# Feed-forward start-up: four slots for early weight rows, and a second buffer so the third token tile starts sooner

A Trainium2 kernel in raw Bass, reviewed for correctness before it was run.

## The reference

~~~python
import numpy as np
import jax
import jax.numpy as jnp
def _softmax(x, axis=-1):
    return jax.nn.softmax(x, axis=axis)
def _gelu(x):
    return jax.nn.gelu(x, approximate=True)
def _silu(x):
    return jax.nn.silu(x)
def _sigmoid(x):
    return jax.nn.sigmoid(x)
def _layernorm(x, axis=-1, eps=1e-05):
    m = jnp.mean(x, axis=axis, keepdims=True)
    v = jnp.var(x, axis=axis, keepdims=True)
    return (x - m) / jnp.sqrt(v + eps)
def _scatter_add(tgt, idx, src, axis=0):
    return tgt.at[idx].add(src)
def _segment_sum(src, seg, n):
    return jax.ops.segment_sum(src, seg, n)
kernel_name = 'mk_perceiver_d1_seqx_r2_d7e19f'
def setup_inputs(seed: int=0):
    np.random.seed(seed)
    _w = jnp.asarray
    def _rec_inputs():
        import jax
        import jax.numpy as jnp
        _rk = jax.random.key(seed)
        x = -7.109e-05 + 0.9999 * jax.random.normal(jax.random.fold_in(_rk, 1), (64, 32, 2048), jnp.float32)
        _lenS = 32 - jax.random.randint(jax.random.fold_in(_rk, 7), (64,), 0, max(1, 32 // 4) + 1, jnp.int32)
        _lenS2 = 257 - jax.random.randint(jax.random.fold_in(_rk, 8), (64,), 0, max(1, 257 // 4) + 1, jnp.int32)
        _ctx_4096P = jax.random.normal(jax.random.fold_in(_rk, 11), (64, 16, 2048), jnp.float32)
        _ctx_4096c = jax.random.dirichlet(jax.random.fold_in(_rk, 511), 0.3 * jnp.ones((16,), jnp.float32), (64, 257))
        _ctx_4096t = jnp.einsum('bsk,bkd->bsd', _ctx_4096c, _ctx_4096P)
        _ctx_4096t = _ctx_4096t * jax.lax.rsqrt(jnp.mean(jnp.square(_ctx_4096t)) + 1e-12) * 0.953939
        ctx_4096 = -0.00010331 + 0.999899 * (_ctx_4096t + 0.3 * jax.random.normal(jax.random.fold_in(_rk, 611), (64, 257, 2048), jnp.float32))
        return (x, ctx_4096)
    x, ctx_4096 = _rec_inputs()
    def _L0_xattn_setup():
        import jax, jax.numpy as jnp
        import numpy as np
        key = jax.random.key(seed)
        k1, k2 = jax.random.split(key)
        B, Lq, Lk, D = (16, 512, 1024, 2048)
        query = jax.random.normal(k1, (B, Lq, D), dtype=jnp.float32)
        key_t = jax.random.normal(k2, (B, Lk, D), dtype=jnp.float32)
        return {'query': query, 'key': key_t}
    _L0_xattn_all = _L0_xattn_setup()
    _L0_xattn_in = {k: v for k, v in _L0_xattn_all.items() if k in ()}
    del _L0_xattn_all
    def _L0_attn_setup():
        import jax, jax.numpy as jnp
        import numpy as np
        EMB_DIM = 2048
        N_HEADS = 32
        QKV_DIM = EMB_DIM // N_HEADS
        B, S = (4, 2048)
        key = jax.random.key(seed)
        ks = jax.random.split(key, 7)
        std = 1.0 / np.sqrt(EMB_DIM)
        x = jax.random.normal(ks[0], (B, S, EMB_DIM), dtype=jnp.float32)
        Wq = jax.random.normal(ks[1], (EMB_DIM, QKV_DIM, N_HEADS), dtype=jnp.float32) * std
        bq = jnp.zeros((QKV_DIM, N_HEADS), dtype=jnp.float32)
        Wk = jax.random.normal(ks[2], (EMB_DIM, QKV_DIM, 1), dtype=jnp.float32) * std
        bk = jnp.zeros((QKV_DIM, 1), dtype=jnp.float32)
        Wv = jax.random.normal(ks[3], (EMB_DIM, QKV_DIM, 1), dtype=jnp.float32) * std
        bv = jnp.zeros((QKV_DIM, 1), dtype=jnp.float32)
        return {'x': x, 'Wq': Wq, 'bq': bq, 'Wk': Wk, 'bk': bk, 'Wv': Wv, 'bv': bv}
    _L0_attn_all = _L0_attn_setup()
    _L0_attn_in = {k: v for k, v in _L0_attn_all.items() if k in ('Wq', 'bq', 'Wk', 'bk', 'Wv', 'bv')}
    del _L0_attn_all
    def _L0_ffn_setup():
        import jax, jax.numpy as jnp
        import numpy as np
        OUT, IN, GROUP = (2048, 2048, 32)
        NGROUPS = OUT * IN // GROUP
        key = jax.random.key(seed)
        k1, k2, k3, k4 = jax.random.split(key, 4)
        x = jax.random.normal(k1, (4, 1024, IN), dtype=jnp.float32)
        weight_q3 = jax.random.randint(k2, (NGROUPS, GROUP), 0, 8, dtype=jnp.int32)
        ranges = jnp.sort(jax.random.normal(k3, (NGROUPS, 2), dtype=jnp.float32), axis=-1)
        weight_ranges = ranges.astype(jnp.float16)
        bias = jax.random.normal(k4, (OUT,), dtype=jnp.float16)
        return {'x': x, 'weight_q3': weight_q3, 'weight_ranges': weight_ranges, 'bias': bias}
    _L0_ffn_all = _L0_ffn_setup()
    _L0_ffn_in = {k: v for k, v in _L0_ffn_all.items() if k in ('weight_q3', 'weight_ranges', 'bias')}
    del _L0_ffn_all
    return {'x': x, 'ctx_4096': ctx_4096, 'L0_attn_Wq': _L0_attn_in['Wq'], 'L0_attn_bq': _L0_attn_in['bq'], 'L0_attn_Wk': _L0_attn_in['Wk'], 'L0_attn_bk': _L0_attn_in['bk'], 'L0_attn_Wv': _L0_attn_in['Wv'], 'L0_attn_bv': _L0_attn_in['bv'], 'L0_ffn_weight_q3': _L0_ffn_in['weight_q3'], 'L0_ffn_weight_ranges': _L0_ffn_in['weight_ranges'], 'L0_ffn_bias': _L0_ffn_in['bias']}
def reference(x, ctx_4096, L0_attn_Wq, L0_attn_bq, L0_attn_Wk, L0_attn_bk, L0_attn_Wv, L0_attn_bv, L0_ffn_weight_q3, L0_ffn_weight_ranges, L0_ffn_bias):
    import jax
    import jax.numpy as jnp
    def _L0_xattn_ref(query, key):
        import jax, jax.numpy as jnp
        import numpy as np
        a = jnp.einsum('bqd,bkd->bqk', query, key)
        e = jax.nn.softmax(a, axis=-1)
        c = jnp.einsum('bqk,bkd->bqd', e, key)
        return c
    def _L0_attn_ref(x, Wq, bq, Wk, bk, Wv, bv):
        import jax, jax.numpy as jnp
        import numpy as np
        EMB_DIM = 2048
        N_HEADS = 32
        QKV_DIM = EMB_DIM // N_HEADS
        B, S = (4, 2048)
        q = jnp.einsum('bsD,Ddh->bsdh', x, Wq) + bq
        k = (jnp.einsum('bsD,Ddh->bsdh', x, Wk) + bk)[..., 0]
        v = (jnp.einsum('bsD,Ddh->bsdh', x, Wv) + bv)[..., 0]
        qkv_dim = q.shape[-2]
        n_heads = q.shape[-1]
        scale = 1.0 / jnp.sqrt(jnp.asarray(qkv_dim, dtype=q.dtype))
        scores = jnp.einsum('bsdh,bse->bsde', q, k) * scale
        p = jax.nn.softmax(scores, axis=-1)
        o = jnp.einsum('bsde,bse->bsd', p, v)
        out = jnp.broadcast_to(o[..., None], o.shape + (n_heads,))
        return out.reshape(x.shape[:-1] + (qkv_dim * n_heads,))
    def _L0_ffn_ref(x, weight_q3, weight_ranges, bias):
        import jax, jax.numpy as jnp
        import numpy as np
        OUT, IN, GROUP = (2048, 2048, 32)
        NGROUPS = OUT * IN // GROUP
        r = weight_ranges.astype(jnp.float32)
        x_min = r[:, 0:1]
        x_max = r[:, 1:2]
        w = weight_q3.astype(jnp.float32) / 7.0 * (x_max - x_min) + x_min
        w = w.reshape(OUT, IN)
        out = jnp.einsum('bsi,oi->bso', x, w) + bias.astype(jnp.float32)
        return out
    x = x + _L0_xattn_ref(_layernorm(x, axis=-1), ctx_4096)
    x = x + _L0_attn_ref(_layernorm(x, axis=-1), L0_attn_Wq, L0_attn_bq, L0_attn_Wk, L0_attn_bk, L0_attn_Wv, L0_attn_bv)
    x = x + _L0_ffn_ref(_layernorm(x, axis=-1), L0_ffn_weight_q3, L0_ffn_weight_ranges, L0_ffn_bias)
    return x
_drawn_inputs = setup_inputs
def setup_inputs(seed=0):
    import zlib
    import numpy as np
    out = dict(_drawn_inputs(seed))
    spreads = {'L0_attn_bq': (0.0, 0.1), 'L0_attn_bk': (0.0, 0.1), 'L0_attn_bv': (0.0, 0.1)}
    factors = {}
    for name, (base, spread) in spreads.items():
        noise = np.random.default_rng([zlib.crc32(name.encode()), seed]).standard_normal(out[name].shape)
        drawn = base * np.exp(spread * noise) if base else spread * noise
        out[name] = jnp.asarray(drawn.astype(out[name].dtype))
    for name, factor in factors.items():
        out[name] = (out[name] * factor).astype(out[name].dtype)
    return out
~~~

## The kernel before

This version passed the check below.

Parts that the change does not touch are left out, as marked.

~~~python
from contextlib import ExitStack
import concourse.bass as bass
from concourse import mybir
F32 = mybir.dt.float32
F16 = mybir.dt.float16
BF16 = mybir.dt.bfloat16
I32 = mybir.dt.int32
NS = 4
LEVELS = 7.0
ALU = mybir.AluOpType
ACT = mybir.ActivationFunctionType
AX = mybir.AxisListType
P = 128
EPS = 1e-5
LO = 2048.0
class Shared:
    def __init__(self, xa, x2, last, w_nat, xb, w_low_last, prod, w_high_last, xn1T, step_of, least_of, rng,
                 qkv, top, den, num, rden, o, q_rows, ranges, rng_loaded, rows_loaded, range_step, ranges_ready,
                 scaled, w_ready):
        self.xa, self.x2 = xa, x2
        self.last, self.w_nat = last, w_nat
        self.xb, self.w_low_last = xb, w_low_last
        self.prod, self.w_high_last = prod, w_high_last
        self.xn1T, self.step_of, self.least_of, self.rng = xn1T, step_of, least_of, rng
        self.qkv, self.top, self.den, self.num, self.rden, self.o = qkv, top, den, num, rden, o
        self.q_rows, self.ranges = q_rows, ranges
        self.rng_loaded, self.rows_loaded = rng_loaded, rows_loaded
        self.range_step, self.ranges_ready = range_step, ranges_ready
        self.scaled, self.w_ready = scaled, w_ready
def wait(eng, sem, value):
    if isinstance(value, int) and value <= 0:
        return
    eng.wait_ge(sem, value)
# ... lines 34 to 46 left out
def build(nc, x, ctx_kv, Wq, bq, Wk, bk, Wv, bv, q3, ranges, bias, out):
    B, Q, D = x.shape
    K = ctx_kv.shape[1]
    DH, H = Wq.shape[1], Wq.shape[2]
    NB = P // Q
    NT = B // NB
    DC = D // P
    KC = K // P
    DB = D // 512
    CPB = 512 // P
    NW = 3 * DH
    GROUP = q3.shape[1]
    G = D // GROUP
# ... lines 60 to 62 left out
    x2_dram = nc.dram_tensor("x2_scratch", (B * Q, D), F32).ap()
    with ExitStack() as ctx:
        def sb(name, shape, dt):
            return ctx.enter_context(nc.sbuf_tensor(name, shape, dt))
        def sem(name):
            return ctx.enter_context(nc.semaphore(name))
# ... lines 69 to 71 left out
        OT = D // P
        xa = sb("xa", [P, 2, D], F32)
        last = sb("last", [P, 2, D], F32)
        xb = sb("xb", [P, 2, D], F32)
        prod = sb("prod", [P, 2 * D], F32)
        xn1T = sb("xn1T", [P, DC, P], F32)
        steps = xn1T[:].rearrange("p c n -> p (c n)")
        shared = Shared(
            xa=xa, x2=xa,
            last=last, w_nat=last,
            xb=xb, w_low_last=xb[:].rearrange("p a d -> p (a d)").bitcast(F16)
                               .rearrange("p (c n) -> p c n", n=512),
            prod=prod[:].rearrange("p (s q k) -> p s q k", s=NS, k=DH),
            w_high_last=prod[:].bitcast(F16).rearrange("p (c n) -> p c n", n=512),
            xn1T=xn1T,
            step_of=steps[:, 0:OT * G].rearrange("p (t g) -> p t g", g=G),
            least_of=steps[:, OT * G:2 * OT * G].rearrange("p (t g) -> p t g", g=G),
            rng=xa[:, 0, :].bitcast(F16)[:, 0:OT * G * 2].rearrange("p (t g r) -> p t g r", g=G, r=2),
            qkv=sb("qkv", [P, 2, 3 * DH], F32),
            top=sb("top", [P, 2, DH], F32),
            den=sb("den", [P, DH], F32),
            num=sb("num", [P, DH], F32),
            rden=sb("rden", [P, DH], F32),
            o=sb("o", [P, DH], F32),
            q_rows=q3.rearrange("(t p g) r -> t p (g r)", p=P, g=G),
            ranges=ranges.rearrange("(t p g) r -> p t g r", p=P, g=G),
            rng_loaded=sem("rng_loaded"),
            rows_loaded=[sem(f"rows_loaded{n}") for n in range(2)],
            range_step=sem("range_step"),
            ranges_ready=sem("ranges_ready"),
            scaled=sem("scaled"),
            w_ready=sem("w_ready"))
        attention(nc, ident, consts, consts_ready, x_tok, ctx_kv, Wq, bq, Wk, bk, Wv, bv, x2_dram, shared,
                  NT, NB, Q, D, DC, KC, DB, CPB, DH, H, NW, GROUP, G)
        feed_forward(nc, ident, consts, x2_dram, bias, out_tok, shared, NT, D, DC, DB, CPB, DH, H, GROUP, G)
def scale_rows(nc, dve, w, t, GROUP, G):
    dve.wait_ge(w.rows_loaded[t % 2], 16 * (t // 2 + 1))
    nc.vector.tensor_tensor(w.w_nat[:, t % 2, :].rearrange("p (g r) -> p g r", r=GROUP),
                            w.w_nat[:, t % 2, :].bitcast(I32).rearrange("p (g r) -> p g r", r=GROUP),
                            w.step_of[:, t, :].unsqueeze(2).broadcast_to((P, G, GROUP)),
                            ALU.mult).then_inc(w.scaled, 1)
def add_least(nc, pool, w, t, GROUP, G):
    pool.wait_ge(w.scaled, t + 1)
    rows = w.w_nat[:, t % 2, :].rearrange("p (g r) -> p g r", r=GROUP)
    nc.gpsimd.tensor_tensor(rows, rows, w.least_of[:, t, :].unsqueeze(2).broadcast_to((P, G, GROUP)),
                            ALU.add).then_inc(w.w_ready, 1)
def norm_factors(nc, pool, link, stats, factors, consts):
    v, y, a, r, nb = (factors[:, n:n + 1] for n in range(5))
    minus_half, eps, three_halves, minus_one = (consts[:, n:n + 1] for n in range(4))
    link(nc.gpsimd.tensor_tensor(v, stats[:, 1:2], eps, ALU.add))
    link(nc.gpsimd.tensor_tensor(y, v, minus_half, ALU.pow))
    link(nc.gpsimd.tensor_tensor(a, y, y, ALU.mult))
    link(nc.gpsimd.tensor_tensor(a, a, v, ALU.mult))
    link(nc.gpsimd.tensor_tensor(a, a, minus_half, ALU.mult))
    link(nc.gpsimd.tensor_tensor(a, a, three_halves, ALU.add))
    link(nc.gpsimd.tensor_tensor(r, y, a, ALU.mult))
    link(nc.gpsimd.tensor_tensor(a, stats[:, 0:1], r, ALU.mult))
    return nc.gpsimd.tensor_tensor(nb, a, minus_one, ALU.mult)
NORM_LINKS = 8
NORM_CONSTS = (-0.5, EPS, 1.5, -1.0)
CONSTS_READY = 6
def attention(nc, ident, consts, consts_ready, x_tok, ctx_kv, Wq, bq, Wk, bk, Wv, bv, x2_dram, shared,
              NT, NB, Q, D, DC, KC, DB, CPB, DH, H, NW, GROUP, G):
    SCALE = float(DH) ** -0.5
    DS = DH // NS
    K0 = KC * P
    WRING = 3
    XN2_PAIR = 4
    PROJECT_AT = 8
    PV_ORDER = tuple(range(1, DB)) + (0,)
    EXP_AFTER = (1, 3, 5, 7)
    W_EARLY = 3
    with ExitStack() as ctx:
        def sb(name, shape, dt=F32):
            return ctx.enter_context(nc.sbuf_tensor(name, shape, dt))
        def psum(name, shape):
            return ctx.enter_context(nc.psum_tensor(name, shape, F32))
        def sem(name):
            return ctx.enter_context(nc.semaphore(name))
# ... lines 151 to 248 left out
        def _(sp):
            def load_x(i, p, freed=0):
                row0 = at(sp, i * P)
                wait(sp, residual_ready, freed)
                sp.dma_start(xa[:, p, :], x_tok[bass.ds(row0, P), :]).then_inc(x_loaded[p], 16)
            def load_last(i, p):
                batch = [at(sp, i * NB + b) for b in range(NB)]
# ... lines 256 to 277 left out
            def store_x2(m, p):
                row0 = at(sp, m * P)
                wait(sp, x2_ready, m + 1)
                sp.dma_start(x2_dram[bass.ds(row0, P), :], xb[:, p, :]).then_inc(x2_stored[p], 16)
            load_x(0, 0)
            load_first(0, 0)
# ... lines 284 to 298 left out
            sp.wait_ge(residual_ready, NT - 1)
            sp.dma_start(shared.rng, shared.ranges).then_inc(shared.rng_loaded, 16)
            sp.dma_start(last[:, 0, :].bitcast(I32), shared.q_rows[0]).then_inc(shared.rows_loaded[0], 16)
            sp.wait_ge(residual_ready, NT)
            sp.dma_start(last[:, 1, :].bitcast(I32), shared.q_rows[1]).then_inc(shared.rows_loaded[1], 16)
            for p in range(2):
                sp.wait_ge(x2_stored[p], 16 * (NT // 2 - 1))
        @block.tensor
        def _(pe):
            def turn(n, s, blocks):
                wait(pe, bank_emptied[s], n - 1)
                for j, block_in in enumerate(blocks):
                    mm = nc.tensor.transpose(bank[s][:, j * P:(j + 1) * P], block_in, ident[:])
                mm.then_inc(bank_full[s], 1)
            def turn_tokens(n, source):
                for u in range(4):
                    turn(n, u, [source[:, (4 * u + j) * P:(4 * u + j + 1) * P] for j in range(4)])
# ... lines 316 to 387 left out
        def _(act):
# ... lines 389 to 394 left out
            def exp_slice(m, s):
                act.wait_ge(prod_ready, m * NS + (s + 1))
                nc.scalar.activation(prod[:, s], prod[:, s], ACT.Exp, scale=SCALE).then_inc(exp_ready, 1)
            def empty_chunk(i, c):
                wait(act, chunk_scored, i * DC + (c - 3))
# ... lines 400 to 430 left out
        def _(dve):
            def stats1(i, p):
                dve.wait_ge(x_loaded[p], landed(i, p))
                wait(dve, factors1_ready, i)
                for d in range(DB):
                    nc.vector.bn_stats(bn1[:, d], xa[:, p, d * 512:(d + 1) * 512]).then_inc(bn1_step, 1)
                dve.wait_ge(bn1_step, (i + 1) * DB)
                pass_by(dve, dve_passed)
                nc.vector.bn_aggr(mv1[:], bn1[:].rearrange("p d s -> p (d s)")).then_inc(stats1_ready, 1)
            def normalise(i, factors_ready, xn_ready, target, source, factors):
                dve.wait_ge(factors_ready, i + 1)
                nc.vector.tensor_scalar(target, source, factors[:, 3:4], factors[:, 4:5], ALU.mult,
                                        ALU.add).then_inc(xn_ready, 1)
            def qkv_out(i, p):
                q, k = qkv[:, p, 0:DH], qkv[:, p, DH:2 * DH]
                dve.wait_ge(qkv_done, i)
                nc.vector.tensor_tensor(qkv[:, p], qkv_sums[:, 0:NW], bias_qkv[:], ALU.add).then_inc(qkv_read, 1)
                dve.wait_ge(qkv_read, i)
                nc.vector.tensor_reduce(kext[:, 0:1], k, AX.X, ALU.max).then_inc(ext_step, 1)
                nc.vector.tensor_reduce(kext[:, 1:2], k, AX.X, ALU.min).then_inc(ext_step, 1)
                dve.wait_ge(ext_step, i * 2)
                nc.vector.tensor_scalar(qlow[:], q, kext[:, 1:2], None, ALU.mult).then_inc(top_step, 1)
                dve.wait_ge(top_step, i)
                nc.vector.scalar_tensor_tensor(top[:, p], q, kext[:, 0:1], qlow[:],
                                               ALU.mult, ALU.max).then_inc(top_ready, 1)
            def sum_probs(m, s):
                dve.wait_ge(exp_ready, m * NS + (s + 1))
                nc.vector.tensor_reduce(den[:, s * DS:(s + 1) * DS], prod[:, s], AX.X,
                                        ALU.add).then_inc(den_ready, 1)
            def sum_weighted(m, s):
                dve.wait_ge(weighted_ready, m * NS + (s + 1))
                nc.vector.tensor_reduce(num[:, s * DS:(s + 1) * DS], prod[:, s], AX.X,
                                        ALU.add).then_inc(num_ready, 1)
            def finish_self(m):
                dve.wait_ge(den_ready, m * NS + NS)
                nc.vector.reciprocal(rden[:], den[:]).then_inc(rden_step, 1)
                dve.wait_ge(rden_step, m + 1)
                dve.wait_ge(num_ready, m * NS + NS)
                nc.vector.tensor_tensor(o[:], num[:], rden[:], ALU.mult).then_inc(o_ready, 1)
            def sum_heads(c):
                dve.wait_ge(w_loaded[c % WRING], 16 * (c // WRING + 1))
                nc.vector.tensor_reduce(wqkv[:, c, 0:DH],
                                        wstage[c % WRING].rearrange("p (d h) -> p d h", h=H),
                                        AX.X, ALU.add).then_inc(w_summed, 1)
            def score_last(i, p):
                dve.wait_ge(last_loaded[p], i * (8 * NB) + (16 - 8 * p) * NB)
# ... lines 477 to 480 left out
            def tile(i, p):
# ... lines 482 to 500 left out
                if more:
                    dve.wait_ge(bank_full[3], xn2_use(i) if late(i, 1) else xn1_use(i))
                    dve.wait_ge(last_scored, i + 1)
                    normalise(i + 1, factors1_ready, xn1_ready, xn[:], xa[:, 1 - p, :], nf1)
# ... lines 505 to 513 left out
                nc.vector.tensor_scalar(row[:, 1:2], row[:, 0:1], s_last[:, p:p + 1], -1.0, ALU.max,
                                        ALU.mult).then_inc(negmax_ready, 1)
                dve.wait_ge(probs_ready, (i + 1) * 2)
                link(nc.vector.tensor_tensor(row[:, 4:5], row[:, 2:3], row[:, 3:4], ALU.add))
# ... lines 518 to 521 left out
                nc.vector.scalar_tensor_tensor(xb[:, p, :], last[:, p, :], row[:, 6:7], xa[:, p, :], ALU.mult,
                                               ALU.add).then_inc(residual_ready, 1)
                if isinstance(i, int) and i == 1:
                    qkv_out(i, 0)
                dve.wait_ge(residual_ready, i + 1)
                wait(dve, factors2_ready, i)
                for n, d in enumerate(PV_ORDER):
                    part = xb[:, p, d * 512:(d + 1) * 512]
                    dve.wait_ge(pv_filled, i * DB + (n + 1))
                    nc.vector.scalar_tensor_tensor(part, pvb[n % 2][:], row[:, 5:6], part, ALU.mult,
                                                   ALU.add).then_inc(pv_emptied, 1)
                    dve.wait_ge(pv_emptied, i * DB + (n + 1))
                    nc.vector.bn_stats(bn2[:, d], part).then_inc(bn2_step, 1)
                dve.wait_ge(bn2_step, (i + 1) * DB)
                pass_by(dve, dve_passed)
                nc.vector.bn_aggr(mv2[:], bn2[:].rearrange("p d s -> p (d s)")).then_inc(stats2_ready, 1)
                if isinstance(i, int) and i == NT - 1:
# ... lines 539 to 541 left out
                    nc.vector.tensor_scalar(shared.least_of, shared.rng[:, :, :, 0], LO, None,
                                            ALU.mult).then_inc(shared.ranges_ready, 1)
                    dve.wait_ge(shared.range_step, 1)
                    nc.vector.tensor_scalar(shared.step_of, shared.step_of, LO / LEVELS, None,
                                            ALU.mult).then_inc(shared.ranges_ready, 1)
                if more:
                    dve.wait_ge(bank_full[3], xn1_use(i + 1))
                if isinstance(i, int) and i == 0:
                    score_last(1, 1)
                dve.wait_ge(last_scored, i + 2 if more else NT)
                normalise(i, factors2_ready, xn2_ready, xn[:], xb[:, p, :], nf2)
            stats1(0, 0)
# ... lines 554 to 556 left out
            nc.vector.tensor_reduce(bias_qkv[:, 0:DH], xb[:, 0, :].rearrange("p (d h) -> p d h", h=H), AX.X,
                                    ALU.add).then_inc(bias_step, 1)
            dve.wait_ge(bias_step, 1)
            tiles(dve, tile)
# ... lines 561 to 570 left out
        def _(pool):
            def factors(i, step, mv, nf, stats_ready, factors_ready, xn_ready):
                link = chain(pool, step, i * NORM_LINKS)
                pool.wait_ge(stats_ready, i + 1)
                wait(pool, xn_ready, i)
                norm_factors(nc, pool, link, mv, nf, consts).then_inc(factors_ready, 1)
            def product(m, p, s):
                n = m * NS + (s + 1)
                S = prod[:, s]
                nc.gpsimd.tensor_tensor(S, qkv[:, p, s * DS:(s + 1) * DS].unsqueeze(2).broadcast_to((P, DS, DH)),
                                        qkv[:, p, DH:2 * DH].unsqueeze(1).broadcast_to((P, DS, DH)),
                                        ALU.mult).then_inc(outer_step, 1)
                pool.wait_ge(outer_step, n)
                nc.gpsimd.tensor_tensor(S, S, top[:, p, s * DS:(s + 1) * DS].unsqueeze(2)
                                        .broadcast_to((P, DS, DH)), ALU.subtract).then_inc(prod_ready, 1)
            def weigh(m, p, s):
                pool.wait_ge(den_ready, m * NS + (s + 1))
                S = prod[:, s]
                nc.gpsimd.tensor_tensor(S, S, qkv[:, p, 2 * DH:3 * DH].unsqueeze(1).broadcast_to((P, DS, DH)),
                                        ALU.mult).then_inc(weighted_ready, 1)
            def products(m, p, slices):
                pool.wait_ge(top_ready, m + 1)
                for s in slices:
                    product(m, p, s)
            def add_self(m, p):
                pool.wait_ge(o_ready, m + 1)
                rows = xb[:, p, :].rearrange("p (d h) -> p d h", h=H)
                nc.gpsimd.tensor_tensor(rows, rows,
                                        o[:].unsqueeze(2).broadcast_to((P, DH, H)),
                                        ALU.add).then_inc(x2_ready, 1)
            def tile(i, p):
                for s in range(NS):
# ... lines 603 to 607 left out
                factors(i, norm2_step, mv2, nf2, stats2_ready, factors2_ready, xn2_ready)
            nc.gpsimd.memset(ident[:], 0.0).then_inc(consts_ready, 1)
            for n, value in enumerate(NORM_CONSTS):
                nc.gpsimd.memset(consts[:, n:n + 1], value).then_inc(consts_ready, 1)
            pool.wait_ge(consts_ready, CONSTS_READY - 1)
            nc.gpsimd.affine_select(out=ident[:], in_=ident[:], compare_op=ALU.not_equal, fill=1.0, base=0,
# ... lines 614 to 647 left out
def feed_forward(nc, ident, consts, x2_dram, bias, out_tok, shared, NT, D, DC, DB, CPB, DH, H, GROUP, G):
    SCALE = float(DH) ** -0.5
    DS = DH // NS
    SELF_ADDS = (5, 10)
    SELF_PRODUCTS = (5, 6, 7, 8)
    SELF_EXPS = (5, 6, 7, 8)
    SELF_SUMS = {5: (0,), 6: (1,), 7: (2,), 8: (3,), 9: (4, 5, 6, 7)}
    SELF_WEIGHS = {9: (0, 1, 2, 3)}
    SELF_FINISH = 9
    SELF_STORES = (7, 12)
    OT = D // P
    with ExitStack() as ctx:
        def sb(name, shape, dt=F32):
            return ctx.enter_context(nc.sbuf_tensor(name, shape, dt))
        def sem(name):
            return ctx.enter_context(nc.semaphore(name))
        w_high = [sb(f"w_high{d}", [P, DC, 512], F16)[:] for d in range(DB - 1)] + [shared.w_high_last]
        w_low = [sb(f"w_low{d}", [P, DC, 512], F16)[:] for d in range(DB - 1)] + [shared.w_low_last]
        bias_row = sb("bias_row", [P, D], F16)
        xn3 = sb("xn3", [P, D])
        w_nat, x2 = shared.w_nat, shared.x2
        xb, qkv, top, prod = shared.xb, shared.qkv, shared.top, shared.prod
        den, num, rden, o = shared.den, shared.num, shared.rden, shared.o
        x_high = sb("x_high", [P, 2, DC, P], F16)
        x_low = sb("x_low", [P, 2, DC, P], F16)
        x_small = sb("x_small", [P, 2, DC, P], F16)
        bn3 = sb("bn3", [P, DB, 6])
        mv3 = sb("mv3", [P, 2])
        nf3 = sb("nf3", [P, 5])
        bank = [ctx.enter_context(nc.psum_tensor(f"turned{n}", [P, 512], F32)) for n in range(4)]
        y = [ctx.enter_context(nc.psum_tensor(f"y{n}", [P, 512], F32)) for n in range(DB)]
# ... lines 679 to 704 left out
        TPB = CPB
# ... lines 706 to 713 left out
        def landed(i, p):
            return i * 8 + (16 - 8 * p)
        def rows_use(t):
            return t + 1 if t < TPB else t + 3
        def token_use(i):
            return TPB + 1 + i if isinstance(i, int) and i < 2 else i + (OT + 1)
        block = ctx.enter_context(nc.Block())
        @block.sync
        def _(sp):
            def load_x2(i, p, freed=None):
                row0 = at(sp, i * P)
                if freed is not None:
                    sp.wait_ge(*freed)
                sp.dma_start(x2[:, p, :], x2_dram[bass.ds(row0, P), :]).then_inc(x2_loaded[p], 16)
            def store(i, p, count):
                row0 = at(sp, i * P)
                sp.wait_ge(y_emptied, count)
                sp.dma_start(out_tok[bass.ds(row0, P), :], x2[:, p, :]).then_inc(out_stored[p], 16)
            def load_rows(t):
                sp.wait_ge(turned_full[3], rows_use(t - 2))
                sp.dma_start(w_nat[:, t % 2, :].bitcast(I32), shared.q_rows[t]
                             ).then_inc(shared.rows_loaded[t % 2], 16)
            def store_self(m, p):
                sp.wait_ge(self_added, p + 1)
                sp.dma_start(x2_dram[m * P:(m + 1) * P, :], xb[:, p, :]).then_inc(self_stored, 16)
            for p in range(2):
                load_x2(p, p)
            sp.dma_start(bias_row[:], bias.unsqueeze(0).broadcast_to((P, D))).then_inc(bias_loaded, 16)
            for t in range(2, OT):
                load_rows(t)
                if t == SELF_STORES[0]:
                    store_self(NT - 2, 0)
                if t == SELF_STORES[1]:
                    store_self(NT - 1, 1)
            store(0, 0, 2 * DB - 1)
            load_x2(2, 0, freed=(out_stored[0], 16))
            def tile(i, p):
                store(i - 1, 1 - p, i * DB)
                if more(i):
                    load_x2(i + 1, 1 - p, freed=(out_stored[1 - p], landed(i - 1, 1 - p)))
            tiles(sp, tile)
            store(NT - 1, 1, NT * DB)
            for p in range(2):
                sp.wait_ge(out_stored[p], 16 * (NT // 2))
        @block.tensor
        def _(pe):
            def turn(n, s, blocks):
                wait(pe, turned_emptied[s], n - 1)
                for j, block_in in enumerate(blocks):
                    mm = nc.tensor.transpose(bank[s][:, j * P:(j + 1) * P], block_in, ident[:])
                mm.then_inc(turned_full[s], 1)
            def turn_tokens(i):
                pe.wait_ge(xn3_ready, i + 1)
                for u in range(4):
                    turn(token_use(i), u, [xn3[:, (4 * u + j) * P:(4 * u + j + 1) * P] for j in range(4)])
            def turn_rows(t):
                pe.wait_ge(shared.w_ready, t + 1)
                for u in range(4):
                    turn(rows_use(t), u, [w_nat[:, t % 2, (4 * u + j) * P:(4 * u + j + 1) * P] for j in range(4)])
            def product(p, d, bank_of, filled):
                wait(pe, y_emptied, filled - (DB - 1))
                for c in range(DC):
                    nc.tensor.matmul(y[bank_of][:], x_high[:, p, c, :], w_high[d][:, c, :],
                                     start=(c == 0), stop=False)
                    nc.tensor.matmul(y[bank_of][:], x_low[:, p, c, :], w_high[d][:, c, :],
                                     start=False, stop=False)
                    mm = nc.tensor.matmul(y[bank_of][:], x_small[:, p, c, :], w_low[d][:, c, :],
                                          start=False, stop=(c == DC - 1))
                mm.then_inc(y_filled, 1)
            for t in range(TPB):
                turn_rows(t)
            turn_tokens(0)
            turn_tokens(1)
            for d in range(DB):
                for u in range(4):
                    pe.wait_ge(turned_emptied[u], rows_use(TPB * (d + 1) - 1))
                for p in range(2):
                    pe.wait_ge(small_ready, p + 1)
                    product(p, d, (2 * d + p) % DB, 2 * d + p)
                    if d + 1 < DB:
                        turn_rows(TPB * (d + 1) + 2 * p)
                        turn_rows(TPB * (d + 1) + 2 * p + 1)
            turn_tokens(2)
            def tile(i, p):
                pe.wait_ge(small_ready, i + 1)
                for d in range(DB):
                    if d == 2 and more(i):
                        turn_tokens(i + 1)
                    product(p, d, d, i * DB + d)
            tiles(pe, tile)
        @block.scalar
        def _(act):
            def token_high(i, p):
                for u in range(4):
                    act.wait_ge(turned_full[u], token_use(i))
                    nc.scalar.copy(x_high[:, p, 4 * u:4 * u + 4, :].rearrange("p c n -> p (c n)"),
                                   bank[u][:]).then_inc(high_ready, 1)
            def rows_high(t):
                if t == OT - TPB:
                    act.wait_ge(self_totals, NS)
                for u in range(4):
                    act.wait_ge(turned_full[u], rows_use(t))
                    nc.scalar.activation(w_high[t // TPB][:, 4 * u:4 * u + 4, (t % TPB) * P:(t % TPB + 1) * P],
                                         bank[u][:].rearrange("p (c n) -> p c n", n=P), ACT.Copy,
# ... lines 818 to 822 left out
            for t in range(TPB, OT):
                rows_high(t)
                if t in SELF_EXPS:
                    s = SELF_EXPS.index(t)
                    act.wait_ge(self_products, s + 1)
                    nc.scalar.activation(prod[:, s], prod[:, s], ACT.Exp, scale=SCALE).then_inc(self_exps, 1)
            token_high(2, 0)
            def tile(i, p):
                if more(i):
                    token_high(i + 1, 1 - p)
            tiles(act, tile)
        @block.vector
        def _(dve):
            def stats(i, p):
                dve.wait_ge(x2_loaded[p], landed(i, p))
                wait(dve, factors3_ready, i)
                for d in range(DB):
                    nc.vector.bn_stats(bn3[:, d], x2[:, p, d * 512:(d + 1) * 512]).then_inc(bn3_step, 1)
                dve.wait_ge(bn3_step, (i + 1) * DB)
                pass_by(dve, dve_passed3)
                nc.vector.bn_aggr(mv3[:], bn3[:].rearrange("p d s -> p (d s)")).then_inc(stats3_ready, 1)
            def normalise(i, p):
                dve.wait_ge(factors3_ready, i + 1)
                if late(i, 1):
                    dve.wait_ge(turned_full[3], token_use(i - 1) if isinstance(i, int) else i + OT)
                nc.vector.tensor_scalar(xn3[:], x2[:, p, :], nf3[:, 3:4], nf3[:, 4:5], ALU.mult,
                                        ALU.add).then_inc(xn3_ready, 1)
            def token_low(i, p):
                for u in range(4):
                    dve.wait_ge(high_ready, 4 * (token_use(i) - 1) + u + 1 if isinstance(i, int)
                                else i * 4 + (4 * OT + u + 1))
                    part = slice(4 * u, 4 * u + 4)
                    nc.vector.tensor_tensor(x_low[:, p, part, :].rearrange("p c n -> p (c n)"), bank[u][:],
                                            x_high[:, p, part, :].rearrange("p c n -> p (c n)"),
                                            ALU.subtract).then_inc(turned_emptied[u], 1)
                nc.vector.tensor_scalar(x_small[:, p], x_high[:, p], 1.0 / LO, None,
                                        ALU.mult).then_inc(small_ready, 1)
            def rows_low(t):
                if t == OT - TPB:
                    dve.wait_ge(self_stored, 32)
                for u in range(4):
                    part = (slice(None), slice(4 * u, 4 * u + 4), slice((t % TPB) * P, (t % TPB + 1) * P))
                    dve.wait_ge(high_ready, 4 * (rows_use(t) - 1) + u + 1)
                    nc.vector.scalar_tensor_tensor(w_low[t // TPB][part], w_high[t // TPB][part], -LO,
                                                   bank[u][:].rearrange("p (c n) -> p c n", n=P),
                                                   ALU.mult, ALU.add).then_inc(turned_emptied[u], 1)
            def add_residual(p, d, bank_of, filled):
                dve.wait_ge(y_filled, filled)
                part = x2[:, p, d * 512:(d + 1) * 512]
                nc.vector.tensor_tensor(part, y[bank_of][:], part, ALU.add).then_inc(y_emptied, 1)
            def sum_self(s):
                if s < NS:
                    dve.wait_ge(self_exps, s + 1)
                    nc.vector.tensor_reduce(den[:, s * DS:(s + 1) * DS], prod[:, s], AX.X,
                                            ALU.add).then_inc(self_summed, 1)
                else:
                    s -= NS
                    dve.wait_ge(self_weighted, s + 1)
                    nc.vector.tensor_reduce(num[:, s * DS:(s + 1) * DS], prod[:, s], AX.X,
                                            ALU.add).then_inc(self_totals, 1)
            def finish_self():
                dve.wait_ge(self_summed, NS)
                nc.vector.reciprocal(rden[:], den[:]).then_inc(self_rden, 1)
                dve.wait_ge(self_rden, 1)
                dve.wait_ge(self_totals, NS)
                dve.wait_ge(self_added, 1)
                nc.vector.tensor_tensor(o[:], num[:], rden[:], ALU.mult).then_inc(self_ready, 1)
            for t in range(TPB):
                if t > 0:
                    scale_rows(nc, dve, shared, t + 1, GROUP, G)
                rows_low(t)
                if t < 2:
                    stats(t, t)
                    if t == 0:
                        normalise(0, 0)
            token_low(0, 0)
            normalise(1, 1)
            token_low(1, 1)
            for d in range(DB):
                for p in range(2):
                    if d + 1 < DB:
                        for t in (TPB * (d + 1) + 2 * p, TPB * (d + 1) + 2 * p + 1):
                            if t + 1 < OT:
                                scale_rows(nc, dve, shared, t + 1, GROUP, G)
                            rows_low(t)
                            for s in SELF_SUMS.get(t, ()):
                                sum_self(s)
                            if t == SELF_FINISH:
                                finish_self()
                    if d == 0:
                        dve.wait_ge(biased, p + 1)
                    add_residual(p, d, (2 * d + p) % DB, 2 * d + p + 1)
            stats(2, 0)
            normalise(2, 0)
            token_low(2, 0)
            def tile(i, p):
                if more(i):
                    stats(i + 1, 1 - p)
                    normalise(i + 1, 1 - p)
                dve.wait_ge(biased, i + 1)
                for d in range(DB):
                    if d == 2 and more(i):
                        token_low(i + 1, 1 - p)
                    add_residual(p, d, d, i * DB + (d + 1))
            tiles(dve, tile)
        @block.gpsimd
        def _(pool):
            def factors(i):
                link = chain(pool, norm3_step, i * NORM_LINKS)
                pool.wait_ge(stats3_ready, i + 1)
                wait(pool, xn3_ready, i)
                norm_factors(nc, pool, link, mv3, nf3, consts).then_inc(factors3_ready, 1)
            def add_bias(i, p):
                pool.wait_ge(xn3_ready, i + 1)
                nc.gpsimd.tensor_tensor(x2[:, p, :], x2[:, p, :], bias_row[:], ALU.add).then_inc(biased, 1)
            def add_self(p):
                rows = xb[:, p, :].rearrange("p (d h) -> p d h", h=H)
                nc.gpsimd.tensor_tensor(rows, rows, o[:].unsqueeze(2).broadcast_to((P, DH, H)),
                                        ALU.add).then_inc(self_added, 1)
            def product(s):
                S = prod[:, s]
                nc.gpsimd.tensor_tensor(S, qkv[:, 1, s * DS:(s + 1) * DS].unsqueeze(2).broadcast_to((P, DS, DH)),
                                        qkv[:, 1, DH:2 * DH].unsqueeze(1).broadcast_to((P, DS, DH)),
                                        ALU.mult).then_inc(self_step, 1)
                pool.wait_ge(self_step, s + 1)
                nc.gpsimd.tensor_tensor(S, S, top[:, 1, s * DS:(s + 1) * DS].unsqueeze(2)
                                        .broadcast_to((P, DS, DH)), ALU.subtract).then_inc(self_products, 1)
            def weigh(s):
                pool.wait_ge(self_summed, s + 1)
                S = prod[:, s]
                nc.gpsimd.tensor_tensor(S, S, qkv[:, 1, 2 * DH:3 * DH].unsqueeze(1).broadcast_to((P, DS, DH)),
                                        ALU.mult).then_inc(self_weighted, 1)
            add_least(nc, pool, shared, 1, GROUP, G)
            factors(0)
            add_least(nc, pool, shared, 2, GROUP, G)
            factors(1)
            for t in range(3, OT):
                add_least(nc, pool, shared, t, GROUP, G)
                if t == 4:
                    pool.wait_ge(bias_loaded, 16)
                    add_bias(0, 0)
                    add_bias(1, 1)
                if t == SELF_ADDS[0]:
                    add_self(0)
                if t in SELF_PRODUCTS:
                    product(SELF_PRODUCTS.index(t))
                for s in SELF_WEIGHS.get(t, ()):
                    weigh(s)
                if t == SELF_ADDS[1]:
# ... lines 972 to 980 left out
_INS = ["x", "ctx_4096", "L0_attn_Wq", "L0_attn_bq", "L0_attn_Wk", "L0_attn_bk", "L0_attn_Wv", "L0_attn_bv",
        "L0_ffn_weight_q3", "L0_ffn_weight_ranges", "L0_ffn_bias"]
def kernel(**inputs):
# ... lines 984 to 988 left out
    for name in _INS:
        a = np.ascontiguousarray(inputs[name])
        arrays[name] = a
        args.append(nc.dram_tensor(name, a.shape, mybir.dt.from_np(a.dtype), kind="ExternalInput").ap())
    shape = arrays["x"].shape
    out = nc.dram_tensor("out", shape, F32, kind="ExternalOutput").ap()
# ... lines 995 to 997 left out
~~~

## The change

The feed-forward start is limited by the two slots that hold raw weight rows, so rows 0 to 7 now rotate through four. Two of the slots are borrowed from `w_high[2]`, which is not written until row 8. Token tiles 0 and 1 stay in `xa`, and tiles from 2 on use `last` once the weight rows have left it. Tile 2 can therefore be loaded, normalised and transposed during the last products of the first two tiles.

~~~diff
--- before.py
+++ after.py
@@ -13,13 +13,13 @@
 P = 128
 EPS = 1e-5
 LO = 2048.0
 class Shared:
-    def __init__(self, xa, x2, last, w_nat, xb, w_low_last, prod, w_high_last, xn1T, step_of, least_of, rng,
+    def __init__(self, xa, x2, last, row_slots, xb, w_low_last, prod, w_high_last, xn1T, step_of, least_of, rng,
                  qkv, top, den, num, rden, o, q_rows, ranges, rng_loaded, rows_loaded, range_step, ranges_ready,
                  scaled, w_ready):
         self.xa, self.x2 = xa, x2
-        self.last, self.w_nat = last, w_nat
+        self.last, self.row_slots = last, row_slots
         self.xb, self.w_low_last = xb, w_low_last
         self.prod, self.w_high_last = prod, w_high_last
         self.xn1T, self.step_of, self.least_of, self.rng = xn1T, step_of, least_of, rng
         self.qkv, self.top, self.den, self.num, self.rden, self.o = qkv, top, den, num, rden, o
@@ -77,9 +77,9 @@
         xn1T = sb("xn1T", [P, DC, P], F32)
         steps = xn1T[:].rearrange("p c n -> p (c n)")
         shared = Shared(
             xa=xa, x2=xa,
-            last=last, w_nat=last,
+            last=last, row_slots=[last[:, n, :] for n in range(2)],
             xb=xb, w_low_last=xb[:].rearrange("p a d -> p (a d)").bitcast(F16)
                                .rearrange("p (c n) -> p c n", n=512),
             prod=prod[:].rearrange("p (s q k) -> p s q k", s=NS, k=DH),
             w_high_last=prod[:].bitcast(F16).rearrange("p (c n) -> p c n", n=512),
@@ -95,25 +95,31 @@
             o=sb("o", [P, DH], F32),
             q_rows=q3.rearrange("(t p g) r -> t p (g r)", p=P, g=G),
             ranges=ranges.rearrange("(t p g) r -> p t g r", p=P, g=G),
             rng_loaded=sem("rng_loaded"),
-            rows_loaded=[sem(f"rows_loaded{n}") for n in range(2)],
+            rows_loaded=[sem(f"rows_loaded{n}") for n in range(4)],
             range_step=sem("range_step"),
             ranges_ready=sem("ranges_ready"),
             scaled=sem("scaled"),
             w_ready=sem("w_ready"))
         attention(nc, ident, consts, consts_ready, x_tok, ctx_kv, Wq, bq, Wk, bk, Wv, bv, x2_dram, shared,
                   NT, NB, Q, D, DC, KC, DB, CPB, DH, H, NW, GROUP, G)
         feed_forward(nc, ident, consts, x2_dram, bias, out_tok, shared, NT, D, DC, DB, CPB, DH, H, GROUP, G)
+EARLY_ROWS = 8
+def row_slot(t):
+    return t % 4 if t < EARLY_ROWS else t % 2
+def rows_landed(t):
+    return 16 * (t // 4 + 1 if t < EARLY_ROWS else (t - EARLY_ROWS) // 2 + EARLY_ROWS // 4 + 1)
 def scale_rows(nc, dve, w, t, GROUP, G):
-    dve.wait_ge(w.rows_loaded[t % 2], 16 * (t // 2 + 1))
-    nc.vector.tensor_tensor(w.w_nat[:, t % 2, :].rearrange("p (g r) -> p g r", r=GROUP),
-                            w.w_nat[:, t % 2, :].bitcast(I32).rearrange("p (g r) -> p g r", r=GROUP),
+    rows = w.row_slots[row_slot(t)]
+    dve.wait_ge(w.rows_loaded[row_slot(t)], rows_landed(t))
+    nc.vector.tensor_tensor(rows.rearrange("p (g r) -> p g r", r=GROUP),
+                            rows.bitcast(I32).rearrange("p (g r) -> p g r", r=GROUP),
                             w.step_of[:, t, :].unsqueeze(2).broadcast_to((P, G, GROUP)),
                             ALU.mult).then_inc(w.scaled, 1)
 def add_least(nc, pool, w, t, GROUP, G):
     pool.wait_ge(w.scaled, t + 1)
-    rows = w.w_nat[:, t % 2, :].rearrange("p (g r) -> p g r", r=GROUP)
+    rows = w.row_slots[row_slot(t)].rearrange("p (g r) -> p g r", r=GROUP)
     nc.gpsimd.tensor_tensor(rows, rows, w.least_of[:, t, :].unsqueeze(2).broadcast_to((P, G, GROUP)),
                             ALU.add).then_inc(w.w_ready, 1)
 def norm_factors(nc, pool, link, stats, factors, consts):
     v, y, a, r, nb = (factors[:, n:n + 1] for n in range(5))
@@ -664,9 +670,13 @@
         w_high = [sb(f"w_high{d}", [P, DC, 512], F16)[:] for d in range(DB - 1)] + [shared.w_high_last]
         w_low = [sb(f"w_low{d}", [P, DC, 512], F16)[:] for d in range(DB - 1)] + [shared.w_low_last]
         bias_row = sb("bias_row", [P, D], F16)
         xn3 = sb("xn3", [P, D])
-        w_nat, x2 = shared.w_nat, shared.x2
+        spare = w_high[2].rearrange("p c n -> p (c n)").bitcast(F32)
+        shared.row_slots += [spare[:, n * D:(n + 1) * D] for n in range(2)]
+        row_slots = shared.row_slots
+        def x2(i, p):
+            return shared.x2[:, p, :] if isinstance(i, int) and i < 2 else shared.last[:, p, :]
         xb, qkv, top, prod = shared.xb, shared.qkv, shared.top, shared.prod
         den, num, rden, o = shared.den, shared.num, shared.rden, shared.o
         x_high = sb("x_high", [P, 2, DC, P], F16)
         x_low = sb("x_low", [P, 2, DC, P], F16)
@@ -723,31 +733,34 @@
             def load_x2(i, p, freed=None):
                 row0 = at(sp, i * P)
                 if freed is not None:
                     sp.wait_ge(*freed)
-                sp.dma_start(x2[:, p, :], x2_dram[bass.ds(row0, P), :]).then_inc(x2_loaded[p], 16)
+                sp.dma_start(x2(i, p), x2_dram[bass.ds(row0, P), :]).then_inc(x2_loaded[p], 16)
             def store(i, p, count):
                 row0 = at(sp, i * P)
                 sp.wait_ge(y_emptied, count)
-                sp.dma_start(out_tok[bass.ds(row0, P), :], x2[:, p, :]).then_inc(out_stored[p], 16)
+                sp.dma_start(out_tok[bass.ds(row0, P), :], x2(i, p)).then_inc(out_stored[p], 16)
             def load_rows(t):
-                sp.wait_ge(turned_full[3], rows_use(t - 2))
-                sp.dma_start(w_nat[:, t % 2, :].bitcast(I32), shared.q_rows[t]
-                             ).then_inc(shared.rows_loaded[t % 2], 16)
+                if t >= 4:
+                    sp.wait_ge(turned_full[3], rows_use(t - (4 if t < EARLY_ROWS + 2 else 2)))
+                sp.dma_start(row_slots[row_slot(t)].bitcast(I32), shared.q_rows[t]
+                             ).then_inc(shared.rows_loaded[row_slot(t)], 16)
             def store_self(m, p):
                 sp.wait_ge(self_added, p + 1)
                 sp.dma_start(x2_dram[m * P:(m + 1) * P, :], xb[:, p, :]).then_inc(self_stored, 16)
-            for p in range(2):
-                load_x2(p, p)
+            load_rows(2)
+            load_x2(0, 0)
+            load_rows(3)
+            load_x2(1, 1)
             sp.dma_start(bias_row[:], bias.unsqueeze(0).broadcast_to((P, D))).then_inc(bias_loaded, 16)
-            for t in range(2, OT):
+            for t in range(4, OT):
                 load_rows(t)
                 if t == SELF_STORES[0]:
                     store_self(NT - 2, 0)
                 if t == SELF_STORES[1]:
                     store_self(NT - 1, 1)
+            load_x2(2, 0, freed=(turned_full[3], rows_use(OT - 2)))
             store(0, 0, 2 * DB - 1)
-            load_x2(2, 0, freed=(out_stored[0], 16))
             def tile(i, p):
                 store(i - 1, 1 - p, i * DB)
                 if more(i):
                     load_x2(i + 1, 1 - p, freed=(out_stored[1 - p], landed(i - 1, 1 - p)))
@@ -768,9 +781,9 @@
                     turn(token_use(i), u, [xn3[:, (4 * u + j) * P:(4 * u + j + 1) * P] for j in range(4)])
             def turn_rows(t):
                 pe.wait_ge(shared.w_ready, t + 1)
                 for u in range(4):
-                    turn(rows_use(t), u, [w_nat[:, t % 2, (4 * u + j) * P:(4 * u + j + 1) * P] for j in range(4)])
+                    turn(rows_use(t), u, [row_slots[row_slot(t)][:, (4 * u + j) * P:(4 * u + j + 1) * P] for j in range(4)])
             def product(p, d, bank_of, filled):
                 wait(pe, y_emptied, filled - (DB - 1))
                 for c in range(DC):
                     nc.tensor.matmul(y[bank_of][:], x_high[:, p, c, :], w_high[d][:, c, :],
@@ -789,12 +802,13 @@
                     pe.wait_ge(turned_emptied[u], rows_use(TPB * (d + 1) - 1))
                 for p in range(2):
                     pe.wait_ge(small_ready, p + 1)
                     product(p, d, (2 * d + p) % DB, 2 * d + p)
+                    if d == DB - 1 and p == 0:
+                        turn_tokens(2)
                     if d + 1 < DB:
                         turn_rows(TPB * (d + 1) + 2 * p)
                         turn_rows(TPB * (d + 1) + 2 * p + 1)
-            turn_tokens(2)
             def tile(i, p):
                 pe.wait_ge(small_ready, i + 1)
                 for d in range(DB):
                     if d == 2 and more(i):
@@ -836,17 +850,17 @@
             def stats(i, p):
                 dve.wait_ge(x2_loaded[p], landed(i, p))
                 wait(dve, factors3_ready, i)
                 for d in range(DB):
-                    nc.vector.bn_stats(bn3[:, d], x2[:, p, d * 512:(d + 1) * 512]).then_inc(bn3_step, 1)
+                    nc.vector.bn_stats(bn3[:, d], x2(i, p)[:, d * 512:(d + 1) * 512]).then_inc(bn3_step, 1)
                 dve.wait_ge(bn3_step, (i + 1) * DB)
                 pass_by(dve, dve_passed3)
                 nc.vector.bn_aggr(mv3[:], bn3[:].rearrange("p d s -> p (d s)")).then_inc(stats3_ready, 1)
             def normalise(i, p):
                 dve.wait_ge(factors3_ready, i + 1)
                 if late(i, 1):
                     dve.wait_ge(turned_full[3], token_use(i - 1) if isinstance(i, int) else i + OT)
-                nc.vector.tensor_scalar(xn3[:], x2[:, p, :], nf3[:, 3:4], nf3[:, 4:5], ALU.mult,
+                nc.vector.tensor_scalar(xn3[:], x2(i, p), nf3[:, 3:4], nf3[:, 4:5], ALU.mult,
                                         ALU.add).then_inc(xn3_ready, 1)
             def token_low(i, p):
                 for u in range(4):
                     dve.wait_ge(high_ready, 4 * (token_use(i) - 1) + u + 1 if isinstance(i, int)
@@ -865,11 +879,11 @@
                     dve.wait_ge(high_ready, 4 * (rows_use(t) - 1) + u + 1)
                     nc.vector.scalar_tensor_tensor(w_low[t // TPB][part], w_high[t // TPB][part], -LO,
                                                    bank[u][:].rearrange("p (c n) -> p c n", n=P),
                                                    ALU.mult, ALU.add).then_inc(turned_emptied[u], 1)
-            def add_residual(p, d, bank_of, filled):
+            def add_residual(i, p, d, bank_of, filled):
                 dve.wait_ge(y_filled, filled)
-                part = x2[:, p, d * 512:(d + 1) * 512]
+                part = x2(i, p)[:, d * 512:(d + 1) * 512]
                 nc.vector.tensor_tensor(part, y[bank_of][:], part, ALU.add).then_inc(y_emptied, 1)
             def sum_self(s):
                 if s < NS:
                     dve.wait_ge(self_exps, s + 1)
@@ -886,16 +900,18 @@
                 dve.wait_ge(self_rden, 1)
                 dve.wait_ge(self_totals, NS)
                 dve.wait_ge(self_added, 1)
                 nc.vector.tensor_tensor(o[:], num[:], rden[:], ALU.mult).then_inc(self_ready, 1)
-            for t in range(TPB):
-                if t > 0:
-                    scale_rows(nc, dve, shared, t + 1, GROUP, G)
-                rows_low(t)
-                if t < 2:
-                    stats(t, t)
-                    if t == 0:
-                        normalise(0, 0)
+            rows_low(0)
+            scale_rows(nc, dve, shared, 2, GROUP, G)
+            rows_low(1)
+            scale_rows(nc, dve, shared, 3, GROUP, G)
+            stats(0, 0)
+            rows_low(2)
+            normalise(0, 0)
+            scale_rows(nc, dve, shared, 4, GROUP, G)
+            rows_low(3)
+            stats(1, 1)
             token_low(0, 0)
             normalise(1, 1)
             token_low(1, 1)
             for d in range(DB):
@@ -910,21 +926,23 @@
                             if t == SELF_FINISH:
                                 finish_self()
                     if d == 0:
                         dve.wait_ge(biased, p + 1)
-                    add_residual(p, d, (2 * d + p) % DB, 2 * d + p + 1)
-            stats(2, 0)
-            normalise(2, 0)
-            token_low(2, 0)
+                    if d == DB - 1 and p == 0:
+                        stats(2, 0)
+                        normalise(2, 0)
+                    if d == DB - 1 and p == 1:
+                        token_low(2, 0)
+                    add_residual(p, p, d, (2 * d + p) % DB, 2 * d + p + 1)
             def tile(i, p):
                 if more(i):
                     stats(i + 1, 1 - p)
                     normalise(i + 1, 1 - p)
                 dve.wait_ge(biased, i + 1)
                 for d in range(DB):
                     if d == 2 and more(i):
                         token_low(i + 1, 1 - p)
-                    add_residual(p, d, d, i * DB + (d + 1))
+                    add_residual(i, p, d, d, i * DB + (d + 1))
             tiles(dve, tile)
         @block.gpsimd
         def _(pool):
             def factors(i):
@@ -933,9 +951,9 @@
                 wait(pool, xn3_ready, i)
                 norm_factors(nc, pool, link, mv3, nf3, consts).then_inc(factors3_ready, 1)
             def add_bias(i, p):
                 pool.wait_ge(xn3_ready, i + 1)
-                nc.gpsimd.tensor_tensor(x2[:, p, :], x2[:, p, :], bias_row[:], ALU.add).then_inc(biased, 1)
+                nc.gpsimd.tensor_tensor(x2(i, p), x2(i, p), bias_row[:], ALU.add).then_inc(biased, 1)
             def add_self(p):
                 rows = xb[:, p, :].rearrange("p (d h) -> p d h", h=H)
                 nc.gpsimd.tensor_tensor(rows, rows, o[:].unsqueeze(2).broadcast_to((P, DH, H)),
                                         ALU.add).then_inc(self_added, 1)
@@ -952,14 +970,15 @@
                 S = prod[:, s]
                 nc.gpsimd.tensor_tensor(S, S, qkv[:, 1, 2 * DH:3 * DH].unsqueeze(1).broadcast_to((P, DS, DH)),
                                         ALU.mult).then_inc(self_weighted, 1)
             add_least(nc, pool, shared, 1, GROUP, G)
+            add_least(nc, pool, shared, 2, GROUP, G)
+            add_least(nc, pool, shared, 3, GROUP, G)
             factors(0)
-            add_least(nc, pool, shared, 2, GROUP, G)
-            factors(1)
-            for t in range(3, OT):
+            for t in range(4, OT):
                 add_least(nc, pool, shared, t, GROUP, G)
                 if t == 4:
+                    factors(1)
                     pool.wait_ge(bias_loaded, 16)
                     add_bias(0, 0)
                     add_bias(1, 1)
                 if t == SELF_ADDS[0]:
~~~

## The check

The check is the build for the chip, then a run in the instruction-level simulator with its race detector on. The run must end, and the outputs must be finite and agree with the reference within bounds. The ways it can end:

A. it passes
B. a data race: two accesses to the same memory (SBUF, PSUM or DRAM) that nothing orders, a PSUM bank conflict among them
C. a semaphore race: a wait that different increments can meet, or an increment or clear that is not ordered with a wait and can change what the wait sees
D. deadlock or hang: instructions wait on each other for ever, whether the build finds the cycle, the simulator stops, or the run times out
E. NaN or inf turns up in an output or on the way
F. wrong values: finite, but they differ from the reference by more than the check allows
G. a read of memory that was never written or still holds another tile's data, or an access out of bounds
H. the build refuses the kernel: no space, an operand or instruction that the hardware rules do not allow, or a check of the builder such as low-precision accumulation
I. the chip stops the program with an error

## The review, before the run

Sizes: NT = 16, DB = 4, TPB = 4, OT = 16, D = 2048.

**Row slots.**
- `w_high[2]` holds 8192 fp16 per partition, which is 4096 fp32, so `spare` gives two slots of 2048.
- Slots 0 and 1 take rows 0/1, 4/5, 8/9, 10/11, 12/13 and 14/15. `rows_landed` gives 16, 32, 48, 64, 80, 96 in step.
- Slots 2 and 3 take rows 2/3 and 6/7, with 16 and 32.
- `load_rows` waits on the turn of row t-4 for t = 4..9 and of row t-2 from 10 on. That is each slot's previous tenant. Safe.

**Loan of `w_high[2]`.** ACT first writes it in `rows_high(8)`, after `turned_full[u]` reaches `rows_use(8)` = 11. PE is in order, so rows 6 and 7 have been read. The DMA at block start follows the same block boundary that the old `xa` load relied on. Safe.

**Start-up order.**
- DVE scales rows 2, 3, 4 in order, so `scaled` still counts rows.
- Pool runs rows 1, 2, 3, `factors(0)`, row 4, `factors(1)`. `stats(0, 0)` needs nothing from `factors(0)`. `stats(1, 1)` needs `factors3_ready` ≥ 1.
- `normalise(1, 1)` needs `factors(1)`, whose predecessor row 4 was already scaled. No cycle.

**Tile 2 moved forward.**
- `load_x2(2, 0, ...)` waits `turned_full[3]` ≥ `rows_use(14)` = 17, the last read of slot 0.
- `turn_tokens(2)` is still bank use 19, after row 15's use 18.
- It follows `product(0, 3)`, so ACT and DVE overwrite `x_high`, `x_low` and `x_small` half 0 only after its last read.
- `normalise(2, 0)` precedes the seventh `add_residual`, and PE waits for it only before the eighth product. No cycle.
- y banks: `filled - (DB - 1)` still names the previous user of each bank.

**Token buffers.** `stats`, `normalise`, `add_bias`, `add_residual` and `load_x2` inside `tile` use i or i+1, so at least 2, and `last` is right. `last[:, 1, :]` is free for tile 3 because `y_emptied` ≥ 8 comes after row 15's turn.

**Least trusted place: the first trip of SP's `tile`.** It runs `store(i - 1, 1 - p, i * DB)`, so i = 2 must store tile 1, which lives in `xa[:, 1, :]`. The choice is made while building, by `isinstance(i, int) and i < 2`.
- If `tiles` begins a run-time loop at 2, then i - 1 is an expression, and `x2` returns `last[:, 1, :]` on every trip.
- Trip one would then write the dequantised row tile 15 to output tokens 128..255, and the finished tile 1 in `xa` would never be stored.
- The access is ordered by `y_emptied` ≥ 8 and the bytes are initialised, so neither a race nor a NaN would show first. The values would be finite and wrong.

The definition of `tiles` is not shown. Every formula in the earlier version is linear from tile 2 on (`i + (OT + 1)`, `i + OT`, `i * 4 + ...`), so nothing there needed tile 2 peeled as a Python int. Peeling only the final pair, for `more(i)`, is the natural shape. If tile 2 is peeled, the store is correct. No shown line closes this.

**Smaller doubts.**
- The widening bitcast from fp16 to fp32 should build, since the merged dimension is contiguous.
- Removing `w_nat` is harmless unless an omitted line uses it.
- No SBUF tensor is added, and only two semaphores are.
- Arithmetic per element is unchanged.

Chances: A 0.41, B 0.04, C 0.02, D 0.03, E 0.01, F 0.45, G 0.01, H 0.02, I 0.01.

Forecast: F

## The result

The version gave wrong values.

~~~text
output 0 (64, 32, 2048): relative error 1.094e+01 (under 2e-2 is asked for); farthest at (7, 24, 61): -8824.0 for 38.461551666259766
~~~

## The repair

A later version passed the same check. Against the failing version:

~~~diff
--- before.py
+++ after.py
@@ -754,24 +754,24 @@
             sp.dma_start(bias_row[:], bias.unsqueeze(0).broadcast_to((P, D))).then_inc(bias_loaded, 16)
             for t in range(4, OT):
                 load_rows(t)
                 if t == SELF_STORES[0]:
                     store_self(NT - 2, 0)
                 if t == SELF_STORES[1]:
                     store_self(NT - 1, 1)
             load_x2(2, 0, freed=(turned_full[3], rows_use(OT - 2)))
             store(0, 0, 2 * DB - 1)
+            store(1, 1, 2 * DB)
             def tile(i, p):
-                store(i - 1, 1 - p, i * DB)
                 if more(i):
                     load_x2(i + 1, 1 - p, freed=(out_stored[1 - p], landed(i - 1, 1 - p)))
+                store(i, p, (i + 1) * DB)
             tiles(sp, tile)
-            store(NT - 1, 1, NT * DB)
             for p in range(2):
                 sp.wait_ge(out_stored[p], 16 * (NT // 2))
         @block.tensor
         def _(pe):
             def turn(n, s, blocks):
                 wait(pe, turned_emptied[s], n - 1)
                 for j, block_in in enumerate(blocks):
                     mm = nc.tensor.transpose(bank[s][:, j * P:(j + 1) * P], block_in, ident[:])
                 mm.then_inc(turned_full[s], 1)
~~~

## Why

**The fault.** The change splits the token buffer in two and chooses the half with `return shared.x2[:, p, :] if isinstance(i, int) and i < 2 else shared.last[:, p, :]`. That choice is made while the program is built. An `i` that is not a Python int always selects `last`, whatever value it takes at run time.

SP's `tile` stores one tile behind: `store(i - 1, 1 - p, i * DB)`. On the trip for i = 2, p = 0, this must store tile 1. Tile 1 was loaded by `load_x2(1, 1)` and finished by `add_residual(p, p, ...)` with integer p, so it lies in `xa[:, 1, :]`. With a run-time `i`, `x2(i - 1, 1)` gives `last[:, 1, :]` instead. The row address `i * P` inside `store` still comes out as 128.

**What was stored.**
- Slot 1 is `last[:, 1, :]`, and `row_slot(15)` is 1. Its last tenant is weight row tile 15, dequantised in place by `scale_rows` and `add_least`.
- The store waits for `y_emptied` ≥ 8. Row 15 was turned before the products for d = 3, so the slot is complete and no longer needed by then.
- Tile 3 is loaded into that slot only after `out_stored[1]` ≥ `landed(1, 1)` = 16, which is this store's own completion.

Every access is ordered and every byte was written, so the race detector had nothing to report. Tokens 128 to 255 received weights, and the finished tile 1 was never stored.

**The message.**
- Position (7, 24, 61) is token 7·32 + 24 = 248, which lies in tile 1.
- Weights are held multiplied by `LO` = 2048. An fp16 minimum between 4 and 8 in size has steps of 1/256, so the scaled value is a multiple of 8. The value −8824 is 8 · −1103, or 2048 · −4.3086. That fits a group minimum with level 0.
- Dequantised weights have rms of about 0.85, so about 1730 when scaled. In one tile of sixteen this adds about 430 to the overall rms. The feed-forward sum has rms near 38, which gives a ratio near 11. The reported 1.094e+01 fits if the error is a ratio of norms, though the metric is not shown.

**The repair.** `store(1, 1, 2 * DB)` stands before the loop with a Python int, so it reads `xa[:, 1, :]`. Together with taking `store(i - 1, 1 - p, i * DB)` out of the loop, this line removes the fault; alone it would leave the first trip still overwriting tokens 128 to 255. Inside the loop, `store(i, p, (i + 1) * DB)` now covers only tiles from 2 on, for which `last` is the right buffer. Dropping `store(NT - 1, 1, NT * DB)` follows from that shift, because the last trip now stores tile 15 with the same count, 64.

The wait for tile 1 is 8 in both versions, and the later tiles keep their counts and buffers. The repair therefore cures the data path and does not merely quiet the check. The helper `x2` is unchanged and would misdirect any other call that reaches tile 0 or 1 through a run-time expression.

**What is inferred.** The body of `tiles` is among the lines left out. Had the trip for i = 2 used a Python int, the failing version would already have stored `xa[:, 1, :]`, and the repair would have changed no address. Since this edit alone turned failure into a pass, that trip must run with a run-time index.

## On a chip

The fault would do the same harm on a chip: tokens 128 to 255 of the output would hold scaled weights, with no error raised. This rests on the code, because the wrong source address is fixed when the program is built and the semaphores order the wrong copy cleanly.

## The review in hindsight

The review named the cause and the right letter. The step that decided it was to evaluate the changed helper at the one call that passes `i - 1`: "If `tiles` begins a run-time loop at 2, then i - 1 is an expression, and `x2` returns `last[:, 1, :]` on every trip."

It then named the contents of that buffer, row tile 15, and the output tokens, 128 to 255. Both agree with the message. It also saw that `y_emptied` ≥ 8 orders the read, which rules out a race as the first report.

The start of the run-time loop could not be read from the printed lines. The review argued for it from the formulas being linear from tile 2 on, and it kept 0.41 for a pass. That split suits the evidence. One detail of the quoted sentence is loose: on trips with p = 1 the call passes slot 0, so `x2` returns `last[:, 0, :]` there. The trip that matters is the first, with p = 0, so the conclusion stands.

## What to carry to other kernels

When a change makes a buffer depend on the tile number through a build-time test such as `isinstance(i, int) and i < 2`, list every call that passes `i - 1` or `i + 1` from inside a run-time loop. Evaluate the first trip by hand: a call that lags by one still handles the last peeled tile, and it takes the branch meant for later tiles. If the wrong buffer holds written, finite values and its accesses are ordered, this error gives no race or NaN to report, and the comparison with the reference may be all that shows it. Peeling the boundary call with a literal index puts it on the right branch; the loop must then not make that call again, and the loop's remaining stores, waits and counts must be checked again.
